# Grouped channel and positional attention with normalisation, convolution and residual

A Trainium2 kernel in raw Bass, and a series of changes to it. Each change is traced through the code, then its result is given.

The kernel handles 256 channel groups as 128 units of two groups, with six slots of `xt` for loaded units and four output buffers in `sp_buf`. Each engine runs its own stream of `body(t, q, k)` calls, in which the stages of units t-1 to t+3 are interleaved, and SP loads ahead to unit t+5. TensorE forms the means, the channel and position mixes and the 3x3 convolution in PSUM; Scalar squares, evacuates and applies sigmoids; Vector reduces, modulates and forms the output; GpSimd computes powers and gate products. Explicit semaphores order everything: nearly every step increments its own counter, and a consumer waits for a count computed from the unit number. Waits guarded by `later` and `real` cover buffer reuse and the ends of the pipeline.

## The inputs

The reference program's inputs, by name, type and shape:

~~~text
x: float32 [8, 512, 128, 128]
L0_conv_w_cc: float32 [16, 32]
L0_conv_b_cc: float32 [16]
L0_conv_gn1_w: float32 [16]
L0_conv_gn1_b: float32 [16]
L0_conv_w_s1: float32 [16, 16]
L0_conv_b_s1: float32 [16]
L0_conv_w_ph: float32 [16, 16]
L0_conv_b_ph: float32 [16]
L0_conv_w_pw: float32 [16, 16]
L0_conv_b_pw: float32 [16]
L0_conv_w_s3: float32 [16, 16, 3, 3]
L0_conv_b_s3: float32 [16]
L0_conv_gn2_w: float32 [16]
L0_conv_gn2_b: float32 [16]
~~~

## The kernel

This version passes the check below.

~~~python
from contextlib import ExitStack
import concourse.bass as bass
from concourse import mybir
F32 = mybir.dt.float32
BF16 = mybir.dt.bfloat16
ALU = mybir.AluOpType
ACT = mybir.ActivationFunctionType
AX_X = mybir.AxisListType.X
P = 128
N, C, HT, W = 8, 512, 128, 128
CG = 16
RB = P // CG
NB = HT // RB
GROUPS = N * C // CG
PIX = HT * W
WP = W + 2
UNITS = GROUPS // 2
XS = 6
EPS = 1e-5
KW = 3
BB = 4
BANKS = NB // BB
PAIRS = RB // 2
QUAD = 2 * CG
ROW_TILE = P // 2
W_LOADS = 3
PER = XS
LATE = BANKS + 1 + 2 * RB
def conv_attention(nc, x, by_channel, same_channel, row_masks, out):
    x_g = x.rearrange("n (g c) (b r) w -> (n g) r c b w", c=CG, r=RB)
    out_g = out.rearrange("n (g c) (b r) w -> (n g) r c b w", c=CG, r=RB)
    with ExitStack() as ctx:
        def sb(name, shape, dt=F32):
            return ctx.enter_context(nc.sbuf_tensor(name, shape, dt))
        def psum(name, shape):
            return ctx.enter_context(nc.psum_tensor(name, shape, F32))
        def sem(name):
            return ctx.enter_context(nc.semaphore(name))
        xt = sb("xt", [P, XS, 2, NB, W])
        gated = sb("gated", [P, 2, 2, NB + 2, WP])
        sp_buf = sb("sp_buf", [P, 4, NB, W])
        junk = sb("junk", [P, 3, NB * W], BF16)
        weights = sb("weights", [P, by_channel.shape[1]])
        masks = sb("masks", [P, 3, RB])
        mask_pix = sb("mask_pix", [P, RB])
        W_conv = sb("W_conv", [P, KW, P])
        w_part = sb("w_part", [P, 2, KW, P])
        W_s1h = sb("W_s1h", [P, P])
        W_s1w = sb("W_s1w", [P, P])
        W_rows = sb("W_rows", [P, P])
        W_cols = sb("W_cols", [P, P])
        b_pos = sb("b_pos", [P, 2])
        W_ph = sb("W_ph", [P, P])
        W_pw = sb("W_pw", [P, P])
        W_gap = sb("W_gap", [P, P])
        W_gmp = sb("W_gmp", [P, P])
        W_gap_m = sb("W_gap_m", [P, P])
        W_ch_m = sb("W_ch_m", [P, P])
        M_all = sb("M_all", [P, P])
        M_chan = sb("M_chan", [P, P])
        S_chan = sb("S_chan", [P, P])
        sums = sb("sums", [P, 2, 2, NB])
        fold8 = sb("fold8", [P, 2, 8, W])
        fold4 = sb("fold4", [P, 2, 4, W])
        W_rows_m = sb("W_rows_m", [P, P])
        W_cols_m = sb("W_cols_m", [P, P])
        mx = sb("mx", [P, 2, 2])
        all_in = sb("all_in", [P, XS, 4])
        late_in = sb("late_in", [P, 2, LATE])
        early_in = sb("early_in", [P, 2, 1 + BANKS])
        gmx = sb("gmx", [P, 2, 2])
        negm = sb("negm", [P, XS, 2])
        var_e = sb("var_e", [P, 2, 4])
        rstd = sb("rstd", [P, XS, 4])
        gate_h = sb("gate_h", [P, 2, 2, NB])
        gate_hr = sb("gate_hr", [P, 2, 2, NB])
        gate_w = sb("gate_w", [P, 2, 2, W])
        ch = sb("ch", [P, 4, 2])
        cgate = sb("cgate", [P, 2, 2])
        kfac = sb("kfac", [P, XS, 2])
        consts = sb("consts", [P, 8])
        share2 = sb("share2", [P, 4, BANKS])
        negm2 = sb("negm2", [P, 4])
        var2_e = sb("var2_e", [P, 4])
        rstd2 = sb("rstd2", [P, 4])
        scale2 = sb("scale2", [P, 4])
        bias2 = sb("bias2", [P, 4])
        conv_ps = psum("conv_ps", [P, BANKS, BB, W])
        norm_ps = psum("norm_ps", [P, 512])
        pos_ps = psum("pos_ps", [P, 512])
        gn2_ps = psum("gn2_ps", [P, 512])
        cw_ps = psum("cw_ps", [P, 512])
        w_in = sem("w_in")
        w_dve = sem("w_dve")
        w_pe = sem("w_pe")
        w_pool = sem("w_pool")
        x_in = [[sem(f"x_in{s}{j}") for j in range(2)] for s in range(XS)]
        stored = [sem(f"stored{s}") for s in range(4)]
        sums_done = sem("sums_done")
        tot_done = sem("tot_done")
        mx_done = sem("mx_done")
        mxx_done = sem("mxx_done")
        all_mm = sem("all_mm")
        negm_done = sem("negm_done")
        sq_done = sem("sq_done")
        var_done = sem("var_done")
        rstd_done = sem("rstd_done")
        fold8_done = sem("fold8_done")
        fold4_done = sem("fold4_done")
        pos_mm = sem("pos_mm")
        gates_done = sem("gates_done")
        ghr_done = sem("ghr_done")
        gp_done = sem("gp_done")
        mod_done = sem("mod_done")
        conv_mm = sem("conv_mm")
        evac = sem("evac")
        bank_free = sem("bank_free")
        upper_mm = sem("upper_mm")
        upper_ready = sem("upper_ready")
        late_mm = sem("late_mm")
        early_mm = sem("early_mm")
        negm2_done = sem("negm2_done")
        sq2_done = sem("sq2_done")
        var2_done = sem("var2_done")
        rstd2_done = sem("rstd2_done")
        aff2 = sem("aff2")
        sig2 = sem("sig2")
        fin_a = sem("fin_a")
        final = sem("final")
        gmx_done = sem("gmx_done")
        ch_mm = sem("ch_mm")
        ch_var = sem("ch_var")
        ch_norm = sem("ch_norm")
        cgate_done = sem("cgate_done")
        kfac_done = sem("kfac_done")
        def row_partitions(r):
            at = QUAD * (r // 2) + r % 2
            return slice(at, QUAD * (r // 2 + 1), 2)
        def later(n, first):
            return not isinstance(n, int) or n >= first
        def real(u):
            return not isinstance(u, int) or 0 <= u < UNITS
        def turns(eng, body):
            first, last = 1, (UNITS - 4) // PER
            for t in range(1 - XS, first * PER):
                body(t, t % PER, t // PER)
            with eng.Fori(first, last) as turn:
                for q in range(PER):
                    body(turn * PER + q, q, turn)
            for t in range(last * PER, UNITS + 1):
                body(t, t % PER, t // PER)
        def loads(k, q, d):
            return 16 * RB * (k + (q + d) // XS + 1)
        ends = [0]
        for k in (2 * CG, KW * 3 * CG, CG, CG, CG, len(_VECS)):
            ends.append(ends[-1] + k)
        wcc_rep, wconv_rep, ws1_rep, wph_rep, wpw_rep, vec = [
            weights[:, i:e] for i, e in zip(ends[:-1], ends[1:])]
        wcc_rep = wcc_rep.rearrange("p (s o) -> p s o", s=2)
        wconv_rep = wconv_rep.rearrange("p (kw kh o) -> p kw kh o", kw=KW, kh=3)
        V = {n: vec[:, i:i + 1] for i, n in enumerate(_VECS)}
        LATE_MEAN2 = slice(0, BANKS)
        LATE_VAR2 = slice(BANKS, BANKS + 1)
        MAXIMA = slice(BANKS + 1, LATE)
        EARLY_VAR2 = slice(2, 3)
        EARLY_MEAN2 = slice(3, 3 + BANKS)
        def after_late(t):
            return t + 4
        block = ctx.enter_context(nc.Block())
        @block.sync
        def _(sp):
            sp.dma_start(weights[:, :], by_channel).then_inc(w_in, 16)
            sp.dma_start(S_chan[:, :], same_channel).then_inc(w_in, 16)
            sp.dma_start(masks[:], row_masks).then_inc(w_in, 16)
            def body(t, q, k):
                def group(rows, n):
                    size = CG * PIX
                    at = n * size if isinstance(n, int) else sp.snap(n * size)
                    first = rows[0, 0]
                    return [bass.AP(tensor=first.tensor, offset=at + r * W, ap=[list(d) for d in first.ap])
                            for r in range(RB)]
                def load(v, vs, j):
                    if real(v):
                        come = group(x_g, 2 * v + j)
                        if later(v, XS):
                            sp.wait_ge(final, 2 * (v - XS) + j + 1)
                        for r in range(RB):
                            sp.dma_start(xt[row_partitions(r), vs, j], come[r]).then_inc(x_in[vs][j], 16)
                def store(u, s, j):
                    if real(u):
                        g = 2 * (s % 2) + j
                        to = group(out_g, 2 * u + j)
                        sp.wait_ge(final, 2 * u + j + 1)
                        for r in range(RB):
                            sp.dma_start(to[r], sp_buf[row_partitions(r), g]).then_inc(stored[g], 16)
                store(t - 1, (q - 1) % XS, 0)
                store(t - 1, (q - 1) % XS, 1)
                load(t + XS - 1, (q + XS - 1) % XS, 0)
                load(t + XS - 1, (q + XS - 1) % XS, 1)
            turns(sp, body)
            for g in range(4):
                sp.wait_ge(stored[g], 16 * RB * (GROUPS // 4))
        @block.gpsimd
        def _(pool):
            nc.gpsimd.memset(M_all[:, :], 1.0 / (CG * PIX)).then_inc(w_pool, 1)
            nc.gpsimd.memset(consts[:, 0:4], -0.5).then_inc(w_pool, 1)
            nc.gpsimd.memset(consts[:, 4:8], EPS).then_inc(w_pool, 1)
            nc.gpsimd.memset(var_e[:], 1.0).then_inc(w_pool, 1)
            nc.gpsimd.memset(all_in[:], 0.0).then_inc(w_pool, 1)
            nc.gpsimd.memset(late_in[:], 0.0).then_inc(w_pool, 1)
            pool.wait_ge(w_pool, 6)
            pool.wait_ge(w_in, 16 * W_LOADS)
            def rstd2_power(u, s, j):
                g = 2 * (s % 2) + j
                n = 2 * u + j
                pool.wait_ge(var2_done, n + 1)
                if later(n, 4):
                    pool.wait_ge(aff2, 2 * (n - 3))
                nc.gpsimd.tensor_tensor(rstd2[:, g:g + 1], var2_e[:, g:g + 1], consts[:, 0:1],
                                        ALU.pow).then_inc(rstd2_done, 1)
            def gate_products(u, s, j):
                d = s % 2
                if j == 0:
                    pool.wait_ge(ghr_done, u + 1)
                    pool.wait_ge(gates_done, 4 * u + 4)
                if later(u, 2):
                    pool.wait_ge(conv_mm, 8 * (u - 2) + 4 * (j + 1))
                nc.gpsimd.tensor_tensor(gated[:, d, j, 1:1 + NB, 1:1 + W],
                                        gate_w[:, d, j].unsqueeze(1).to_broadcast([P, NB, W]),
                                        gate_hr[:, d, j].unsqueeze(2).to_broadcast([P, NB, W]),
                                        ALU.mult).then_inc(gp_done, 1)
            def rstd_power(u, s):
                if real(u):
                    pool.wait_ge(var_done, u + 1)
                if real(u - 1):
                    pool.wait_ge(ch_var, 6 * (u - 1) + 6)
                if later(u, XS):
                    pool.wait_ge(final, 2 * (u - XS) + 2)
                first = 0 if real(u) else 2
                nc.gpsimd.tensor_tensor(rstd[:, s, first:4], var_e[:, s % 2, first:4], consts[:, first:4],
                                        ALU.pow).then_inc(rstd_done, 1)
            def end_factor(u, s):
                pool.wait_ge(cgate_done, u + 1)
                if later(u, XS):
                    pool.wait_ge(final, 2 * (u - XS) + 2)
                nc.gpsimd.tensor_tensor(kfac[:, s], cgate[:, s % 2], rstd[:, s, 0:2], ALU.mult).then_inc(kfac_done, 1)
            def body(t, q, k):
                a, sa = t + 1, (q + 1) % XS
                b, sb_ = t - 1, (q - 1) % XS
                c, sc = t + 2, (q + 2) % XS
                if real(a):
                    gate_products(a, sa, 0)
                    gate_products(a, sa, 1)
                if real(b):
                    rstd2_power(b, sb_, 0)
                if real(t):
                    end_factor(t, q)
                if real(b):
                    rstd2_power(b, sb_, 1)
                if real(c) or real(a):
                    rstd_power(c, sc)
            turns(pool, body)
        @block.scalar
        def _(act):
            act.wait_ge(w_in, 16 * W_LOADS)
            act.wait_ge(w_pool, 6)
            def evacuate(u, s, n):
                j, k = n // BANKS, n % BANKS
                g = 2 * (s % 2) + j
                act.wait_ge(conv_mm, 8 * u + n + 1)
                if k == 0:
                    if later(u, 2):
                        act.wait_ge(stored[g], 8 * RB * (u - s % 2))
                sums2 = late_in[:, s % 2, k:k + 1] if j == 0 else early_in[:, s % 2, 1 + k:2 + k]
                nc.scalar.activation(sp_buf[:, g, k * BB:(k + 1) * BB], conv_ps[:, k], ACT.Identity,
                                     bias=V["b_s3"], accum_out=sums2).then_inc(evac, 1)
            def square2(u, s, j):
                g = 2 * (s % 2) + j
                n = 2 * u + j
                if j == 0:
                    act.wait_ge(late_mm, after_late(u))
                    sums2 = gn2_ps[:, LATE_MEAN2]
                else:
                    act.wait_ge(early_mm, u + 1)
                    sums2 = cw_ps[:, EARLY_MEAN2]
                if later(n, 4):
                    act.wait_ge(sig2, n - 3)
                nc.scalar.activation(share2[:, g], sums2, ACT.Copy, scale=-1.0,
                                     accum_out=negm2[:, g:g + 1]).then_inc(negm2_done, 1)
                act.wait_ge(negm2_done, n + 1)
                act.wait_ge(evac, BANKS * (n + 1))
                if later(n, 1):
                    act.wait_ge(sq2_done, n)
                squares = early_in[:, s % 2, 0:1] if j == 0 else late_in[:, (s + 1) % 2, BANKS:BANKS + 1]
                nc.scalar.activation(junk[:, 2], sp_buf[:, g].rearrange("p b w -> p (b w)"), ACT.Square,
                                     bias=negm2[:, g:g + 1], accum_out=squares).then_inc(sq2_done, 1)
            def variance2(u, s, j):
                g = 2 * (s % 2) + j
                n = 2 * u + j
                if j == 0:
                    act.wait_ge(early_mm, u + 1)
                    squares2 = cw_ps[:, EARLY_VAR2]
                else:
                    act.wait_ge(late_mm, after_late(u + 1))
                    squares2 = gn2_ps[:, LATE_VAR2]
                if later(n, 4):
                    act.wait_ge(rstd2_done, n - 3)
                nc.scalar.activation(var2_e[:, g:g + 1], squares2, ACT.Identity,
                                     bias=consts[:, 4:5]).then_inc(var2_done, 1)
            def spatial_gate(u, s, j):
                g = 2 * (s % 2) + j
                n = 2 * u + j
                act.wait_ge(rstd2_done, n + 1)
                if later(n, 4):
                    act.wait_ge(sig2, n - 3)
                nc.scalar.activation(scale2[:, g:g + 1], rstd2[:, g:g + 1], ACT.Copy,
                                     scale=V["gn2_w"]).then_inc(aff2, 1)
                act.wait_ge(aff2, 2 * n + 1)
                nc.scalar.activation(bias2[:, g:g + 1], negm2[:, g:g + 1], ACT.Identity,
                                     scale=scale2[:, g:g + 1], bias=V["gn2_b"]).then_inc(aff2, 1)
                act.wait_ge(aff2, 2 * n + 2)
                act.wait_ge(sq2_done, n + 1)
                flat = sp_buf[:, g].rearrange("p b w -> p (b w)")
                nc.scalar.activation(flat, flat, ACT.Sigmoid, scale=scale2[:, g:g + 1],
                                     bias=bias2[:, g:g + 1]).then_inc(sig2, 1)
            def square1(u, s, j, come):
                if j == 0:
                    act.wait_ge(negm_done, u + 1)
                act.wait_ge(x_in[s][j], come)
                if later(u, 1):
                    act.wait_ge(sq_done, 2 * u + j - 1)
                nc.scalar.activation(junk[:, j], xt[:, s, j].rearrange("p b w -> p (b w)"), ACT.Square,
                                     bias=negm[:, s, j:j + 1], accum_out=all_in[:, (s + 1) % XS, j:j + 1]).then_inc(sq_done, 1)
            def gates(u, s):
                d = s % 2
                pos = pos_ps[:, 0:2 * (NB + W)].rearrange("p (j n) -> p j n", j=2)
                act.wait_ge(pos_mm, u + 1)
                act.wait_ge(rstd_done, u + 1)
                for j in range(2):
                    nc.scalar.activation(gate_h[:, d, j], pos[:, j, 0:NB], ACT.Sigmoid,
                                         scale=rstd[:, s, j:j + 1], bias=b_pos[:, 0:1]).then_inc(gates_done, 1)
                if later(u, 2):
                    act.wait_ge(gp_done, 2 * (u - 1))
                for j in range(2):
                    nc.scalar.activation(gate_w[:, d, j], pos[:, j, NB:NB + W], ACT.Sigmoid,
                                         scale=rstd[:, s, j:j + 1], bias=b_pos[:, 1:2]).then_inc(gates_done, 1)
            def channel_variance(u, s):
                act.wait_ge(ch_mm, u + 1)
                if later(u, 1):
                    act.wait_ge(cgate_done, u)
                for j in range(2):
                    nc.scalar.activation(ch[:, 0, j:j + 1], cw_ps[:, j:j + 1], ACT.Identity,
                                         scale=rstd[:, s, j:j + 1], bias=V["b_cc"]).then_inc(ch_var, 1)
                for j in range(2):
                    act.wait_ge(ch_var, 6 * u + j + 1)
                    nc.scalar.activation(ch[:, 1, j:j + 1], ch[:, 0, j:j + 1], ACT.Identity, scale=-1.0,
                                         bias=ch[:, 0, j:j + 1]).then_inc(ch_var, 1)
                act.wait_ge(ch_var, 6 * u + 4)
                nc.scalar.activation(ch[:, 2], ch[:, 1], ACT.Square).then_inc(ch_var, 1)
                act.wait_ge(ch_var, 6 * u + 5)
                if later(u, 1):
                    act.wait_ge(rstd_done, u)
                nc.scalar.activation(var_e[:, (s + 1) % 2, 2:4], ch[:, 2], ACT.Identity,
                                     bias=consts[:, 4:5]).then_inc(ch_var, 1)
            def channel_gate(u, s):
                act.wait_ge(rstd_done, u + 2)
                for j in range(2):
                    nc.scalar.activation(ch[:, 3, j:j + 1], ch[:, 1, j:j + 1], ACT.Copy,
                                         scale=rstd[:, (s + 1) % XS, 2 + j:3 + j]).then_inc(ch_norm, 1)
                act.wait_ge(ch_norm, 2 * u + 2)
                if later(u, 2):
                    act.wait_ge(kfac_done, u - 1)
                nc.scalar.activation(cgate[:, s % 2], ch[:, 3], ACT.Sigmoid, scale=V["gn1_w"],
                                     bias=V["gn1_b"]).then_inc(cgate_done, 1)
            def body(t, q, k):
                a, sa = t + 1, (q + 1) % XS
                b, sb_ = t - 1, (q - 1) % XS
                c, sc = t + 2, (q + 2) % XS
                if real(b):
                    evacuate(b, sb_, 7)
                if real(a):
                    gates(a, sa)
                if real(t):
                    channel_gate(t, q)
                if real(c):
                    square1(c, sc, 0, loads(k, q, 2))
                if real(t):
                    evacuate(t, q, 0)
                if real(c):
                    square1(c, sc, 1, loads(k, q, 2))
                if real(t):
                    evacuate(t, q, 1)
                if real(b):
                    variance2(b, sb_, 0)
                    square2(b, sb_, 1)
                if real(t):
                    evacuate(t, q, 2)
                if real(b):
                    spatial_gate(b, sb_, 0)
                if real(t):
                    evacuate(t, q, 3)
                    evacuate(t, q, 4)
                if real(a):
                    channel_variance(a, sa)
                if real(t):
                    evacuate(t, q, 5)
                if real(b):
                    variance2(b, sb_, 1)
                if real(t):
                    square2(t, q, 0)
                if real(b):
                    spatial_gate(b, sb_, 1)
                if real(t):
                    evacuate(t, q, 6)
            turns(act, body)
        @block.vector
        def _(dve):
            made = [0]
            def link(ins):
                made[0] += 1
                ins.then_inc(w_dve, 1)
                dve.wait_ge(w_dve, made[0])
            dve.wait_ge(w_in, 16 * W_LOADS)
            def expand(dst, rep, mask):
                by_row = mask.rearrange("p (q t) -> p q t", t=2)
                for pair in range(PAIRS):
                    link(nc.vector.tensor_tensor(
                        dst[:, QUAD * pair:QUAD * (pair + 1)].rearrange("p (o t) -> p o t", t=2),
                        rep.unsqueeze(2).to_broadcast([P, CG, 2]),
                        by_row[:, pair].unsqueeze(1).to_broadcast([P, CG, 2]), ALU.mult))
            for kw in range(KW):
                expand(W_conv[:, kw], wconv_rep[:, kw, 1], masks[:, 1])
                for i, kh in enumerate((0, 2)):
                    expand(w_part[:, i, kw], wconv_rep[:, kw, kh], masks[:, kh])
                    link(nc.vector.tensor_tensor(W_conv[:, kw], W_conv[:, kw], w_part[:, i, kw], ALU.add))
            expand(W_s1h[:, :], ws1_rep[:, :], masks[:, 1])
            expand(W_ph[:, :], wph_rep[:, :], masks[:, 1])
            expand(W_pw[:, :], wpw_rep[:, :], masks[:, 1])
            expand(W_gmp[:, :], wcc_rep[:, 1], masks[:, 1])
            for dst, rep in ((W_s1w, ws1_rep[:, :]), (W_gap, wcc_rep[:, 0])):
                for pair in range(PAIRS):
                    link(nc.vector.tensor_scalar(
                        dst[:, QUAD * pair:QUAD * (pair + 1)].rearrange("p (o t) -> p o t", t=2),
                        rep.unsqueeze(2).to_broadcast([P, CG, 2]), 1.0 / RB, None, ALU.mult))
            link(nc.vector.tensor_tensor(W_ch_m[:, :], W_gap[:, :], W_gmp[:, :], ALU.add))
            link(nc.vector.tensor_scalar(W_gap_m[:, :], W_gap[:, :], 1.0 / (NB * W), None, ALU.mult))
            link(nc.vector.tensor_scalar(M_chan[:, :], S_chan[:, :], 1.0 / PIX, None, ALU.mult))
            link(nc.vector.tensor_scalar(mask_pix[:, :], masks[:, 1], float(PIX), None, ALU.mult))
            dve.wait_ge(w_pe, 1)
            link(nc.vector.tensor_copy(W_rows_m[:, :], pos_ps[:, 0:P]))
            link(nc.vector.tensor_copy(W_cols_m[:, :], pos_ps[:, P:2 * P]))
            link(nc.vector.tensor_scalar(W_rows[:, :], pos_ps[:, 0:P], 1.0 / W, None, ALU.mult))
            link(nc.vector.tensor_scalar(W_cols[:, :], pos_ps[:, P:2 * P], 1.0 / NB, None, ALU.mult))
            link(nc.vector.tensor_tensor(W_gap_m[:, :], W_gap_m[:, :], norm_ps[:, 0:P], ALU.subtract))
            link(nc.vector.tensor_tensor(b_pos[:, :], pos_ps[:, 2 * P:2 * P + 2], vec[:, 4:6], ALU.add))
            link(nc.vector.memset(gated[:].rearrange("p s j b w -> p (s j b w)"), 0.0))
            def gate_x(u, s, j):
                g = 2 * (s % 2) + j
                n = 2 * u + j
                flat = sp_buf[:, g].rearrange("p b w -> p (b w)")
                dve.wait_ge(sig2, n + 1)
                nc.vector.scalar_tensor_tensor(flat, xt[:, s, j].rearrange("p b w -> p (b w)"), negm[:, s, j:j + 1],
                                               flat, ALU.add, ALU.mult).then_inc(fin_a, 1)
            def add_x(u, s, j):
                g = 2 * (s % 2) + j
                n = 2 * u + j
                flat = sp_buf[:, g].rearrange("p b w -> p (b w)")
                dve.wait_ge(fin_a, n + 1)
                dve.wait_ge(kfac_done, u + 1)
                nc.vector.scalar_tensor_tensor(flat, flat, kfac[:, s, j:j + 1],
                                               xt[:, s, j].rearrange("p b w -> p (b w)"),
                                               ALU.mult, ALU.add).then_inc(final, 1)
            def fold_columns(u, s):
                if later(u, 1):
                    dve.wait_ge(fold4_done, u)
                nc.vector.tensor_tensor(fold8[:], xt[:, s, :, 0:8], xt[:, s, :, 8:16], ALU.add).then_inc(fold8_done, 1)
                dve.wait_ge(fold8_done, u + 1)
                if later(u, 1):
                    dve.wait_ge(pos_mm, u)
                nc.vector.tensor_tensor(fold4[:], fold8[:, :, 0:4], fold8[:, :, 4:8], ALU.add).then_inc(fold4_done, 1)
            def row_sums(u, s, j, come):
                dve.wait_ge(x_in[s][j], come)
                if later(u, 2):
                    dve.wait_ge(pos_mm, u - 1)
                nc.vector.tensor_reduce(sums[:, s % 2, j], xt[:, s, j], AX_X, ALU.add).then_inc(sums_done, 1)
            def totals(u, s):
                dve.wait_ge(sums_done, 2 * u + 2)
                if later(u, XS):
                    dve.wait_ge(ch_mm, u - XS + 1)
                nc.vector.tensor_reduce(all_in[:, s, 2:4], sums[:, s % 2], AX_X, ALU.add).then_inc(tot_done, 1)
            def maxima(u, s):
                if later(u, 1):
                    dve.wait_ge(mxx_done, u)
                nc.vector.tensor_reduce(mx[:, s % 2], xt[:, s].rearrange("p j b w -> p j (b w)"), AX_X,
                                        ALU.max).then_inc(mx_done, 1)
                dve.wait_ge(mx_done, u + 1)
                if later(u, 2):
                    dve.wait_ge(late_mm, after_late(u - 5))
                nc.vector.tensor_tensor(late_in[:, (s + 1) % 2, MAXIMA].rearrange("p (j r) -> p j r", j=2),
                                        mx[:, s % 2].unsqueeze(2).to_broadcast([P, 2, RB]),
                                        mask_pix[:, :].unsqueeze(1).to_broadcast([P, 2, RB]),
                                        ALU.mult).then_inc(mxx_done, 1)
            def channel_maxima(u, s):
                dve.wait_ge(late_mm, after_late(u - 3))
                if real(u - 4):
                    dve.wait_ge(var2_done, 2 * (u - 4) + 2)
                if real(u - 3):
                    dve.wait_ge(negm2_done, 2 * (u - 3) + 1)
                if later(u, 2):
                    dve.wait_ge(ch_mm, u - 1)
                nc.vector.tensor_reduce(gmx[:, s % 2], gn2_ps[:, MAXIMA].rearrange("p (j r) -> p j r", j=2),
                                        AX_X, ALU.max).then_inc(gmx_done, 1)
            def variance1(u, s):
                dve.wait_ge(all_mm, u + 2)
                if later(u, 2):
                    dve.wait_ge(rstd_done, u - 1)
                nc.vector.tensor_scalar(var_e[:, s % 2, 0:2], norm_ps[:, 0:2], EPS, None, ALU.add).then_inc(var_done, 1)
            def mean1(u, s):
                dve.wait_ge(all_mm, u + 1)
                if later(u, XS):
                    dve.wait_ge(final, 2 * (u - XS) + 2)
                nc.vector.tensor_scalar(negm[:, s], norm_ps[:, 2:4], -1.0, None, ALU.mult).then_inc(negm_done, 1)
            def scaled_row_gate(u, s):
                dve.wait_ge(gates_done, 4 * u + 4)
                dve.wait_ge(rstd_done, u + 1)
                if later(u, 2):
                    dve.wait_ge(gp_done, 2 * (u - 1))
                nc.vector.tensor_tensor(gate_hr[:, s % 2], gate_h[:, s % 2],
                                        rstd[:, s, 0:2].unsqueeze(2).to_broadcast([P, 2, NB]),
                                        ALU.mult).then_inc(ghr_done, 1)
            def modulate(u, s, j):
                dve.wait_ge(gp_done, 2 * u + j + 1)
                inner = gated[:, s % 2, j, 1:1 + NB, 1:1 + W]
                nc.vector.scalar_tensor_tensor(inner, xt[:, s, j], negm[:, s, j:j + 1], inner,
                                               ALU.add, ALU.mult).then_inc(mod_done, 1)
            def body(t, q, k):
                a, sa = t + 1, (q + 1) % XS
                b, sb_ = t - 1, (q - 1) % XS
                c, sc = t + 2, (q + 2) % XS
                e, se = t + 3, (q + 3) % XS
                if real(e):
                    row_sums(e, se, 0, loads(k, q, 3))
                if real(a):
                    scaled_row_gate(a, sa)
                if real(e):
                    row_sums(e, se, 1, loads(k, q, 3))
                    totals(e, se)
                if real(c):
                    channel_maxima(c, sc)
                if real(e):
                    maxima(e, se)
                if real(a):
                    modulate(a, sa, 0)
                    modulate(a, sa, 1)
                if real(b):
                    gate_x(b, sb_, 0)
                    add_x(b, sb_, 0)
                if real(c):
                    variance1(c, sc)
                if real(e):
                    mean1(e, se)
                    fold_columns(e, se)
                if real(b):
                    gate_x(b, sb_, 1)
                    add_x(b, sb_, 1)
            turns(dve, body)
        @block.tensor
        def _(pe):
            pe.wait_ge(w_dve, 70)
            pe.wait_ge(w_pool, 6)
            nc.tensor.matmul(norm_ps[:, 0:P], M_all[:, :], W_ch_m[:, :], start=True, stop=True)
            nc.tensor.matmul(pos_ps[:, 0:P], W_s1h[:, :], W_ph[:, :], start=True, stop=True)
            nc.tensor.matmul(pos_ps[:, P:2 * P], W_s1w[:, :], W_pw[:, :], start=True, stop=True)
            nc.tensor.matmul(pos_ps[:, 2 * P:2 * P + 1], W_ph[:, :], V["b_s1"], start=True, stop=True)
            nc.tensor.matmul(pos_ps[:, 2 * P + 1:2 * P + 2], W_pw[:, :], V["b_s1"], start=True,
                             stop=True).then_inc(w_pe, 1)
            pe.wait_ge(w_dve, 77)
            pos = pos_ps[:, 0:2 * (NB + W)].rearrange("p (j n) -> p j n", j=2)
            def mm(ps, lhsT, rhs, start=True, stop=True):
                return nc.tensor.matmul(ps, lhsT, rhs, start=start, stop=stop)
            def body(t, q, k):
                a, sa = t + 1, (q + 1) % XS
                b, sb_ = t - 1, (q - 1) % XS
                c, sc = t + 2, (q + 2) % XS
                dc = sc % 2
                e, se = t + 3, (q + 3) % XS
                def all_channels():
                    if real(c) or real(e):
                        if real(e):
                            pe.wait_ge(tot_done, e + 1)
                        if real(c):
                            pe.wait_ge(sq_done, 2 * c + 2)
                            pe.wait_ge(negm_done, c + 1)
                            if later(c, 1):
                                pe.wait_ge(var_done, c)
                        mm(norm_ps[:, 0:4], M_all[:, :], all_in[:, se]).then_inc(all_mm, 1)
                def late():
                    if real(t):
                        pe.wait_ge(evac, 8 * t + BANKS)
                    if real(b):
                        pe.wait_ge(sq2_done, 2 * b + 2)
                        pe.wait_ge(negm2_done, 2 * b + 2)
                    if real(b - 1):
                        pe.wait_ge(var2_done, 2 * b)
                    if real(e):
                        pe.wait_ge(mxx_done, e + 1)
                    if real(c):
                        pe.wait_ge(gmx_done, c + 1)
                    if real(t) or real(b) or real(e):
                        mm(gn2_ps[:, 0:LATE], M_chan[:, :], late_in[:, q % 2]).then_inc(late_mm, 1)
                def early():
                    if real(b):
                        pe.wait_ge(sq2_done, 2 * b + 1)
                        pe.wait_ge(evac, 8 * b + 8)
                        if later(b, 1):
                            pe.wait_ge(var2_done, 2 * b - 1)
                            pe.wait_ge(negm2_done, 2 * b)
                        mm(cw_ps[:, 2:3 + BANKS], M_chan[:, :], early_in[:, sb_ % 2]).then_inc(early_mm, 1)
                def positions():
                    if real(c):
                        pe.wait_ge(sums_done, 2 * c + 2)
                        pe.wait_ge(fold4_done, c + 1)
                        pe.wait_ge(negm_done, c + 1)
                        if later(c, 1):
                            pe.wait_ge(gates_done, 4 * c)
                        shift = negm[:, sc].unsqueeze(2)
                        mm(pos[:, :, 0:NB], W_rows[:, :], sums[:, dc], stop=False)
                        mm(pos[:, :, 0:NB], W_rows_m[:, :], shift.to_broadcast([P, 2, NB]), start=False)
                        for i in range(4):
                            mm(pos[:, :, NB:NB + W], W_cols[:, :], fold4[:, :, i], start=i == 0, stop=False)
                        mm(pos[:, :, NB:NB + W], W_cols_m[:, :], shift.to_broadcast([P, 2, W]),
                           start=False).then_inc(pos_mm, 1)
                def channel():
                    if real(a):
                        pe.wait_ge(gmx_done, a + 1)
                        pe.wait_ge(tot_done, a + 1)
                        if later(a, 1):
                            pe.wait_ge(ch_var, 6 * (a - 1) + 2)
                        if real(b - 1):
                            pe.wait_ge(negm2_done, 2 * b)
                        mm(cw_ps[:, 0:2], W_gap_m[:, :], all_in[:, sa, 2:4], stop=False)
                        mm(cw_ps[:, 0:2], W_gmp[:, :], gmx[:, sa % 2], start=False).then_inc(ch_mm, 1)
                def tiles(u, d, n, half, kw, start):
                    j, k = n // BANKS, n % BANKS
                    for o in range(PAIRS):
                        band = 1 + BB * k
                        if half == 1 and o == 0:
                            band -= 1
                        if half == 0 and o == PAIRS - 1:
                            band += 1
                        rows = slice(ROW_TILE * half, ROW_TILE * (half + 1))
                        cols = slice(QUAD * o, QUAD * (o + 1))
                        ins = mm(conv_ps[cols, k], W_conv[rows, kw, cols],
                                 gated[rows, d, j, band:band + BB, kw:kw + W], start=start and kw == 0,
                                 stop=not start and kw == KW - 1)
                    return ins
                def slot(n, first=0, last=KW):
                    if real(t) and first == 0:
                        if n % BANKS == 0:
                            pe.wait_ge(mod_done, 2 * t + n // BANKS + 1)
                        if later(8 * t + n, BANKS):
                            pe.wait_ge(evac, 8 * t + n - BANKS + 1)
                        pe.sem_inc(bank_free, 1)
                    for kw in range(first, last):
                        if real(t):
                            ins = tiles(t, q % 2, n, 0, kw, True)
                            if kw == KW - 1:
                                ins.then_inc(upper_mm, 1)
                        if real(t) if n > 0 else real(b):
                            if kw == 0:
                                pe.wait_ge(upper_mm, 8 * t + n)
                                pe.sem_inc(upper_ready, 1)
                            if n > 0:
                                ins = tiles(t, q % 2, n - 1, 1, kw, False)
                            else:
                                ins = tiles(b, sb_ % 2, 7, 1, kw, False)
                            if kw == KW - 1:
                                ins.then_inc(conv_mm, 1)
                slot(0)
                slot(1)
                slot(2)
                channel()
                early()
                for n in range(3, 7):
                    slot(n)
                late()
                all_channels()
                positions()
                slot(7)
            turns(pe, body)
_VECS = ["b_cc", "gn1_w", "gn1_b", "b_s1", "b_ph", "b_pw", "b_s3", "gn2_w", "gn2_b"]
def kernel(**inputs):
    import numpy as np
    import concourse.bacc as bacc
    from concourse.bass_utils import run_bass_kernel_spmd
    def get(name):
        return np.asarray(inputs["L0_conv_" + name])
    p = np.arange(P)
    c, r = p % QUAD // 2, 2 * (p // QUAD) + p % 2
    o = np.arange(RB)
    same_channel = (c[:, None] == c[None, :]).astype(np.float32)
    row_masks = np.stack([o[None, :] == (r[:, None] + 1 - kh) % RB for kh in range(3)], 1).astype(np.float32)
    wconv = get("w_s3").transpose(1, 3, 2, 0).reshape(CG, KW * 3 * CG)
    arrays = {
        "x": np.asarray(inputs["x"]),
        "by_channel": np.concatenate([get("w_cc").reshape(CG, 2, CG).transpose(2, 1, 0).reshape(CG, 2 * CG),
                                      wconv, get("w_s1"), get("w_ph").T, get("w_pw").T,
                                      np.stack([get(n) for n in _VECS], 1)], 1)[c],
        "same_channel": same_channel,
        "row_masks": row_masks.reshape(P, 3 * RB),
    }
    arrays = {f"in_{n}": np.ascontiguousarray(a) for n, a in arrays.items()}
    nc = bacc.Bacc("TRN2", target_bir_lowering=False, num_devices=1)
    t = {n[3:]: nc.dram_tensor(n, a.shape, mybir.dt.from_np(a.dtype), kind="ExternalInput").ap()
         for n, a in arrays.items()}
    out = nc.dram_tensor("out_0", (N, C, HT, W), F32, kind="ExternalOutput").ap()
    conv_attention(nc, t["x"], t["by_channel"], t["same_channel"], t["row_masks"], out)
    res = run_bass_kernel_spmd(nc, [arrays], core_ids=[0])
    return res.results[0]["out_0"]
~~~

## The check

Each version is built for the chip and then run in the instruction-level simulator with its race detector on. The run must end, and the outputs must be finite and agree with the reference within bounds. A version can fail by a data race (a PSUM bank conflict among them), a semaphore race, a deadlock, NaN or inf, wrong values, a read of memory that it has not written, or a refusal by the build. The simulator fills memory that was never written with NaN and refuses most reads of bytes that still belong to an earlier tile.

## Change 1, to the kernel above

~~~diff
--- before.py
+++ after.py
@@ -244,13 +244,22 @@
                 if later(u, XS):
                     pool.wait_ge(final, 2 * (u - XS) + 2)
                 nc.gpsimd.tensor_tensor(kfac[:, s], cgate[:, s % 2], rstd[:, s, 0:2], ALU.mult).then_inc(kfac_done, 1)
+            def fold_columns(u, s, come):
+                for j in range(2):
+                    pool.wait_ge(x_in[s][j], come)
+                if later(u, 1):
+                    pool.wait_ge(fold4_done, u)
+                nc.gpsimd.tensor_tensor(fold8[:], xt[:, s, :, 0:8], xt[:, s, :, 8:16], ALU.add).then_inc(fold8_done, 1)
             def body(t, q, k):
                 a, sa = t + 1, (q + 1) % XS
                 b, sb_ = t - 1, (q - 1) % XS
                 c, sc = t + 2, (q + 2) % XS
+                e, se = t + 3, (q + 3) % XS
                 if real(a):
                     gate_products(a, sa, 0)
                     gate_products(a, sa, 1)
+                if real(e):
+                    fold_columns(e, se, loads(k, q, 3))
                 if real(b):
                     rstd2_power(b, sb_, 0)
                 if real(t):
~~~

The change adds a `fold_columns` to the GpSimd stream that waits on `x_in` and `fold4_done`, adds rows of `xt` into `fold8` and increments `fold8_done`; the Vector `fold_columns` stays as printed. Two things are to be checked: whether all writes and reads of `fold8` are ordered across the two engines, and whether each count awaited on `fold8_done` stands for the sum that `fold4` needs.

`fold8` is a single buffer, and two engines now write it for every unit. In the body for t = -3 the unit `e` is 0. Past its setup waits, GpSimd reaches its `fold_columns` with only the two `x_in` waits at 128, because `later(u, 1)` is false. Vector reaches its own after `row_sums`, `totals`, `maxima` and `mean1`. The waits on that path are on `w_in` and `w_pe` in the setup, then on `x_in`, on Vector's own counters and on `all_mm`, which TensorE posts after `tot_done`. The only GpSimd work behind any of them is the six memsets, through `w_pool` and `w_pe`. No line orders the two writes of `fold8`.

`fold8_done` gains two counts per unit, while Vector still awaits `u + 1`. For unit 0 the count 1 can be GpSimd's alone, with Vector's sum unfinished; the Trainium skill's VectorE page says the drain does not make a same-engine read after a write safe. For unit 1 the count 2 is filled by unit 0.

The unordered pair of writes for unit 0 precedes all these reads, so the data race is met there.

Verdict: it fails with a data race.

Result: the version failed with a data race.

~~~text
RaceCondition: Single-core race (core 0)
WRITE(fold8) without proper synchronization with prior op WRITE(fold8) which is Pool instruction #12, but this WRITE is only synchronized with Pool instructions through #10.
Prior Instruction I-1638 :  PL TensorTensor wait:S[x_in01]>=128 out=[dt.float32@fold8_set:[[2048, 128], [1, 2048]]] in=[dt.float32@xt_set:[[24576, 128], [2048, 2], [1, 1024]], dt.float32@xt_set+1024:[[24576, 128], [2048, 2], [1, 1024]]] op=AluOpType.add  update:S[fold8_done]++1
Current Instruction I-4591 : DVE TensorTensor out=[dt.float32@fold8_set:[[2048, 128], [1, 2048]]] in=[dt.float32@xt_set:[[24576, 128], [2048, 2], [1, 1024]], dt.float32@xt_set+1024:[[24576, 128], [2048, 2], [1, 1024]]] op=AluOpType.add  update:S[fold8_done]++1
~~~

## Change 2, to the kernel above

~~~diff
--- before.py
+++ after.py
@@ -136,6 +136,7 @@
         def row_partitions(r):
             at = QUAD * (r // 2) + r % 2
             return slice(at, QUAD * (r // 2 + 1), 2)
+        ROW_ORDER = [r + half for r in range(RB // 2) for half in (0, RB // 2)]
         def later(n, first):
             return not isinstance(n, int) or n >= first
         def real(u):
@@ -191,7 +192,7 @@
                         g = 2 * (s % 2) + j
                         to = group(out_g, 2 * u + j)
                         sp.wait_ge(final, 2 * u + j + 1)
-                        for r in range(RB):
+                        for r in ROW_ORDER:
                             sp.dma_start(to[r], sp_buf[row_partitions(r), g]).then_inc(stored[g], 16)
                 store(t - 1, (q - 1) % XS, 0)
                 store(t - 1, (q - 1) % XS, 1)
@@ -218,11 +219,17 @@
                     pool.wait_ge(aff2, 2 * (n - 3))
                 nc.gpsimd.tensor_tensor(rstd2[:, g:g + 1], var2_e[:, g:g + 1], consts[:, 0:1],
                                         ALU.pow).then_inc(rstd2_done, 1)
+            def scaled_row_gate(u, s):
+                pool.wait_ge(gates_done, 4 * u + 4)
+                if later(u, 2):
+                    pool.wait_ge(gp_done, 2 * (u - 1))
+                nc.gpsimd.tensor_tensor(gate_hr[:, s % 2], gate_h[:, s % 2],
+                                        rstd[:, s, 0:2].unsqueeze(2).to_broadcast([P, 2, NB]),
+                                        ALU.mult).then_inc(ghr_done, 1)
             def gate_products(u, s, j):
                 d = s % 2
                 if j == 0:
                     pool.wait_ge(ghr_done, u + 1)
-                    pool.wait_ge(gates_done, 4 * u + 4)
                 if later(u, 2):
                     pool.wait_ge(conv_mm, 8 * (u - 2) + 4 * (j + 1))
                 nc.gpsimd.tensor_tensor(gated[:, d, j, 1:1 + NB, 1:1 + W],
@@ -249,12 +256,14 @@
                 b, sb_ = t - 1, (q - 1) % XS
                 c, sc = t + 2, (q + 2) % XS
                 if real(a):
+                    scaled_row_gate(a, sa)
                     gate_products(a, sa, 0)
+                if real(t):
+                    end_factor(t, q)
+                if real(a):
                     gate_products(a, sa, 1)
                 if real(b):
                     rstd2_power(b, sb_, 0)
-                if real(t):
-                    end_factor(t, q)
                 if real(b):
                     rstd2_power(b, sb_, 1)
                 if real(c) or real(a):
@@ -376,10 +385,10 @@
                 a, sa = t + 1, (q + 1) % XS
                 b, sb_ = t - 1, (q - 1) % XS
                 c, sc = t + 2, (q + 2) % XS
-                if real(b):
-                    evacuate(b, sb_, 7)
                 if real(a):
                     gates(a, sa)
+                if real(b):
+                    evacuate(b, sb_, 7)
                 if real(t):
                     channel_gate(t, q)
                 if real(c):
@@ -478,13 +487,16 @@
                 if later(u, 1):
                     dve.wait_ge(pos_mm, u)
                 nc.vector.tensor_tensor(fold4[:], fold8[:, :, 0:4], fold8[:, :, 4:8], ALU.add).then_inc(fold4_done, 1)
-            def row_sums(u, s, j, come):
-                dve.wait_ge(x_in[s][j], come)
+            def row_sums(u, s, come):
+                for j in range(2):
+                    dve.wait_ge(x_in[s][j], come)
                 if later(u, 2):
                     dve.wait_ge(pos_mm, u - 1)
-                nc.vector.tensor_reduce(sums[:, s % 2, j], xt[:, s, j], AX_X, ALU.add).then_inc(sums_done, 1)
+                nc.vector.tensor_reduce(sums[:, s % 2].rearrange("p j b -> p (j b)"),
+                                        xt[:, s].rearrange("p j b w -> p (j b) w"), AX_X,
+                                        ALU.add).then_inc(sums_done, 1)
             def totals(u, s):
-                dve.wait_ge(sums_done, 2 * u + 2)
+                dve.wait_ge(sums_done, u + 1)
                 if later(u, XS):
                     dve.wait_ge(ch_mm, u - XS + 1)
                 nc.vector.tensor_reduce(all_in[:, s, 2:4], sums[:, s % 2], AX_X, ALU.add).then_inc(tot_done, 1)
@@ -520,14 +532,6 @@
                 if later(u, XS):
                     dve.wait_ge(final, 2 * (u - XS) + 2)
                 nc.vector.tensor_scalar(negm[:, s], norm_ps[:, 2:4], -1.0, None, ALU.mult).then_inc(negm_done, 1)
-            def scaled_row_gate(u, s):
-                dve.wait_ge(gates_done, 4 * u + 4)
-                dve.wait_ge(rstd_done, u + 1)
-                if later(u, 2):
-                    dve.wait_ge(gp_done, 2 * (u - 1))
-                nc.vector.tensor_tensor(gate_hr[:, s % 2], gate_h[:, s % 2],
-                                        rstd[:, s, 0:2].unsqueeze(2).to_broadcast([P, 2, NB]),
-                                        ALU.mult).then_inc(ghr_done, 1)
             def modulate(u, s, j):
                 dve.wait_ge(gp_done, 2 * u + j + 1)
                 inner = gated[:, s % 2, j, 1:1 + NB, 1:1 + W]
@@ -539,11 +543,7 @@
                 c, sc = t + 2, (q + 2) % XS
                 e, se = t + 3, (q + 3) % XS
                 if real(e):
-                    row_sums(e, se, 0, loads(k, q, 3))
-                if real(a):
-                    scaled_row_gate(a, sa)
-                if real(e):
-                    row_sums(e, se, 1, loads(k, q, 3))
+                    row_sums(e, se, loads(k, q, 3))
                     totals(e, se)
                 if real(c):
                     channel_maxima(c, sc)
@@ -618,7 +618,7 @@
                         mm(cw_ps[:, 2:3 + BANKS], M_chan[:, :], early_in[:, sb_ % 2]).then_inc(early_mm, 1)
                 def positions():
                     if real(c):
-                        pe.wait_ge(sums_done, 2 * c + 2)
+                        pe.wait_ge(sums_done, c + 1)
                         pe.wait_ge(fold4_done, c + 1)
                         pe.wait_ge(negm_done, c + 1)
                         if later(c, 1):
~~~

The change moves `scaled_row_gate` to GpSimd without its `rstd_done` wait, merges the two `row_sums` reductions into one, and reorders stores, `end_factor` and `gates`. Two things are to be checked: whether every wait on `sums_done` counts one increment per unit covering both halves of `sums`, and whether the `gates_done` wait orders the reads of `gate_h` and `rstd` after their writes.

`row_sums` waits on `x_in[s][0]` and `x_in[s][1]`, then one reduction along `w`, for the merged rows `(j b)`, writes all 32 columns of `sums[:, s % 2]` and adds 1 to `sums_done`. Only `totals` and `positions` wait on it, for `u + 1` and `c + 1`. Each count therefore stands for both halves of its unit. Reuse two units later is held by `pos_mm` at `u - 1`.

`gates` increments `gates_done` four times per unit, after its own wait for `rstd_done` at `u + 1`. So `4 * u + 4` on GpSimd covers `gate_h`, `gate_w` and, through Scalar, `rstd`. `gate_products` follows on the same queue and waits for `ghr_done`. GpSimd passes that wait for unit u-2 before it issues `rstd_power` for u, so the `rstd_done` wait in `gates` also protects the old `gate_h`.

`ROW_ORDER` lists 0, 4, 1, 5, 2, 6, 3, 7, so `stored` still gains 128 per store. `gates(a)` needs `pos_mm` and `rstd_done` from the preceding bodies, and `end_factor(t)` needs `cgate_done`, whose producers need nothing from GpSimd's current body. No circle arises.

Verdict: it passes the check.

Result: the version passed the check.

## Change 3, to the kernel above

~~~diff
--- before.py
+++ after.py
@@ -126,9 +126,11 @@
         aff2 = sem("aff2")
         sig2 = sem("sig2")
         fin_a = sem("fin_a")
+        one_plus = sem("one_plus")
         final = sem("final")
         gmx_done = sem("gmx_done")
         ch_mm = sem("ch_mm")
+        ch_in = sem("ch_in")
         ch_var = sem("ch_var")
         ch_norm = sem("ch_norm")
         cgate_done = sem("cgate_done")
@@ -136,19 +138,14 @@
         def row_partitions(r):
             at = QUAD * (r // 2) + r % 2
             return slice(at, QUAD * (r // 2 + 1), 2)
+        ROW_ORDER = [r + half for r in range(RB // 2) for half in (0, RB // 2)]
         def later(n, first):
             return not isinstance(n, int) or n >= first
         def real(u):
             return not isinstance(u, int) or 0 <= u < UNITS
         def turns(eng, body):
-            first, last = 1, (UNITS - 4) // PER
-            for t in range(1 - XS, first * PER):
-                body(t, t % PER, t // PER)
-            with eng.Fori(first, last) as turn:
-                for q in range(PER):
-                    body(turn * PER + q, q, turn)
-            for t in range(last * PER, UNITS + 1):
-                body(t, t % PER, t // PER)
+            for t in range(1 - XS, UNITS + 1):
+                body(t, t % XS, t // XS)
         def loads(k, q, d):
             return 16 * RB * (k + (q + d) // XS + 1)
         ends = [0]
~~~

The change replaces the `Fori` loop in `turns` with one Python loop over all `t`, and declares `one_plus`, `ch_in` and `ROW_ORDER`, which nothing uses. Two things are to be checked: whether `t % XS` and `t // XS` give every `body` the same slot and `loads` count as before, and whether `real` and `later`, now always given integers, keep every wait that a reused buffer needs.

`PER` equals `XS`, 6. The removed code ran t = -5 to 5, then `turn` 1 to 19 with t = 6 to 119, then t = 120 to 128. The new range runs from -5 to 128 without a gap. In the old loop `q` was t % 6 and `turn` was t // 6, so `body` gets the same three numbers. For t = 6k + q, `loads(k, q, 3)` is 128 times (t+3)//6 + 1, the use number of that slot.

For a symbolic argument `real` and `later` returned true. With t from 6 to 119 the units named run from t-2 to t+5, that is 4 to 124, so `real` is still true. The six-slot guards test t or a greater unit, at least 6. The others need at most n = 4, and the smallest such n is 2(t-1) = 10. Every reuse wait stays, with the same count.

`group` now takes its integer branch, `n * size`, giving the same offset that `sp.snap` held. The two unused semaphores bring the total to 59 of the 256 on the core, of which some are reserved, and no instruction touches them or `ROW_ORDER`.

Verdict: it passes the check.

Result: the version passed the check.
